# A change to a kernel

A Trainium2 kernel in raw Bass. Each change is traced through the code before it is run; then its result is given, and at the end why.

## The inputs

The reference program's inputs, by name, type and shape:

~~~text
L0_attn_x: float32 [4, 1024, 256]
L0_attn_Wq: float32 [16, 256, 64]
L0_attn_Wk: float32 [16, 256, 64]
L0_attn_Wv: float32 [16, 256, 64]
L0_attn_proj_w: float32 [256, 1024]
L0_attn_proj_b: float32 [256]
L0_ffn_w_gate: float32 [704, 256]
L0_ffn_w_up: float32 [704, 256]
L0_ffn_w_down: float32 [256, 704]
L0_c: float32 [4, 256]
L0_wmod: float32 [256, 1536]
~~~

## The kernel

This version passes the check below. Parts that the changes do not touch are left out, as marked.

~~~python
from contextlib import ExitStack
import concourse.bass as bass
from concourse import mybir
F32 = mybir.dt.float32
F32R = mybir.dt.float32r
BF16 = mybir.dt.bfloat16
I32 = mybir.dt.int32
ALU = mybir.AluOpType
ACT = mybir.ActivationFunctionType
AX = mybir.AxisListType
P = 128
B, T, E = 4, 1024, 256
H, D = 16, 64
HD = H * D
FF = 704
EC = E // P
PAIRS = B * T // P
KB = HD // P
# ... lines 19 to 25 stand in the diff
SLOTS = 4
UNITS = 10
NEG = -1e30
# ... lines 29 to 31 left out
    [(4, 512, 512, 0)], [(5, 640, 384, 0), (7, 896, 128, 384)], [(6, 768, 256, 0)],
]
UCOLS = [sum(s[2] for s in u) for u in UNIT]
# ... lines 35 to 46 stand in the diff
    def __add__(self, n):
        return Pair(self.half, self.c + n)
    def index(self):
        return self.half * 2 + self.c
    def at(self, per, more):
        return self.half * (2 * per) + (self.c * per + more)
    def at2(self, per, more):
        return self.half * per + (self.c // 2) * per + more
CONSTS = 7
def positive(value):
    return not isinstance(value, int) or value > 0
def in_register(eng, value):
    return value if isinstance(value, int) else eng.to_reg(value)
class Chain:
    def __init__(self, eng, sem, pair=None, per=0, at=0):
        self.eng, self.sem, self.pair, self.per, self.k = eng, sem, pair, per, at
    def link(self, ins, plain=None):
        self.k += 1
        ins.then_inc(self.sem, 1)
        at = self.k if self.pair is None else self.pair.at(self.per, self.k)
        if plain is not None:
            at = in_register(self.eng, at)
            self.eng.wait_ge(plain, CONSTS)
        self.eng.wait_ge(self.sem, at)
def adaln_block(nc, x, Wq, Wk, Wv, proj_w, proj_b, w_gate, w_up, w_down, c, wmod, out):
# ... lines 72 to 76 left out
    with ExitStack() as ctx:
# ... lines 78 to 87 left out
        gu_hi = sb("gu_hi", [P, EC, 2 * FF], F32R)
        gu_lo = sb("gu_lo", [P, EC, 2 * FF], F32R)
        wd_hi = sb("wd_hi", [P, FB, E], F32R)
        wd_lo = sb("wd_lo", [P, FB, E], F32R)
        q_st = sb("q_st", [P, 2, 2 * HD], F32R)
        k_st = sb("k_st", [P, 2, 2 * HD], F32R)
        q_mx = sb("q_mx", [D + 1, 2, 2 * HD], F32R)
        k_one = sb("k_one", [D + 1, 2, 2 * HD], F32R)
        VC = NT * (D + 1)
# ... lines 97 to 100 left out
        o_tok = area[:, SLOTS * 512 + 4 * VC:]
        v_tok = sb("v_tok", [P, 512])
        o_pos = sb("o_pos", [P, 2, 4, D])
        t_hi = sb("t_hi", [P, 512], F32R)
        t_lo = sb("t_lo", [P, 512], F32R)
        xs = sb("xs", [P, 2, E])
# ... lines 107 to 112 left out
        hq = sb("hq", [P, FF])
# ... lines 114 to 118 left out
        st1 = sb("st1", [P, 6])
        mv1 = sb("mv1", [P, 4])
# ... lines 121 to 131 left out
        pS = ps("pS", [P, 512])
        pF = [ps("pF0", [P, 512]), ps("pF1", [P, 512])]
        const_ok = sem("const_ok")
# ... lines 135 to 148 left out
        ln1 = sem("ln1")
# ... lines 150 to 154 left out
        qk_ok = sem("qk_ok")
        qkhi_ok = sem("qkhi_ok")
        qklo_ok = sem("qklo_ok")
# ... lines 158 to 179 left out
        post = sem("post")
# ... lines 181 to 184 left out
        gu_ok = sem("gu_ok")
        tanh_ok = sem("tanh_ok")
# ... lines 187 to 203 left out
        def prepared(n):
# ... lines 205 to 209 left out
            for bank, blocks in enumerate(TB[kind]):
                src = pF[bank][:, 0:len(blocks) * P].rearrange("p (k n) -> p k n", n=P)
                b0, b1 = blocks[0], blocks[-1] + 1
                hi, lo = {"PW": (pw_hi, pw_lo), "GU": (gu_hi, gu_lo), "WD": (wd_hi, wd_lo)}[kind]
# ... lines 214 to 216 left out
        def _(sp):
# ... lines 218 to 224 left out
            for r in range(PAIRS // B):
                sp.dma_start(mod_scr.rearrange("(b r) n -> b r n", b=B)[:, r, :],
                             area[0:B, 0:6 * E]).then_inc(rows_out, 16)
            sp.wait_ge(rows_out, 16 * (PAIRS // B))
            for n, (kind, i) in enumerate(CH):
# ... lines 230 to 233 left out
                if kind == "W":
                    w = (Wq, Wk, Wv)[i // EC].rearrange("h (c e) d -> c e h d", e=P)[i % EC]
                    srcs = [w[0:D], w[D:P]]
                    dst = s.rearrange("p (h d) -> p h d", h=H)
                elif kind == "GU":
# ... lines 239 to 244 left out
                    dst = s[:, 0:E]
                else:
                    w = (proj_w if kind == "PW" else w_down)[i * P:(i + 1) * P, :]
                    srcs = [w[0:D], w[D:P]]
                    dst = s[:, 0:w.shape[1]]
                for k in range(2):
                    sp.dma_start(dst[cuts[k]:cuts[k + 1]], srcs[k]).then_inc(in_w[n % 2], 16)
            def load_x(p):
                at = in_register(sp, p.at(1, -1))
                sp.wait_ge(const_ok, CONSTS)
                if positive(at):
                    sp.wait_ge(hT_ok, at)
                sp.dma_start(xs[:, p.par, :], x_t[p.index()]).then_inc(x_in[p.par], 16)
                at = in_register(sp, p.at(2, 0))
                sp.wait_ge(const_ok, CONSTS)
                if positive(at):
                    sp.wait_ge(mod1, at)
                sp.dma_start(rows1[:, :, :].rearrange("p r e -> p (r e)"),
                             mod_scr[p.index(), 0:2 * E].partition_broadcast(P)).then_inc(r1_in, 16)
            def load_post(p):
                at = in_register(sp, p.at(16, 0))
                sp.wait_ge(const_ok, CONSTS)
                if positive(at):
                    sp.wait_ge(y_out, at)
                sp.dma_start(xr[:, :], x_t[p.index()]).then_inc(xr_in, 16)
# ... lines 270 to 276 stand in the diff
                    sp.dma_start(k_st[D:P, p.par, :].bitcast(F32), k_st[0:D, p.par, :].bitcast(F32)).then_inc(dup_in, 16)
            def v_store(p, u):
                sp.wait_ge(vtok_ok, p.at(2, u + 1))
                sp.dma_start(v_scr[p.par, :, 512 * u:512 * u + 512], v_tok[:, :]).then_inc(v_out, 16)
            def v_load(p):
# ... lines 282 to 287 left out
                for g in range(2):
                    sp.dma_start(v_pos[:, p.par, g, :, 0:D],
                                 v_scr[p.par, D * g:D * g + D, :].rearrange(
                                     "(t a) (i d) -> (a i) t d", t=NT, d=D)).then_inc(v_in, 16)
            def m_copy(p, g):
                sp.wait_ge(mrow_ok, p.at(2, g + 1))
                sp.dma_start(q_mx[D:D + 1, p.par, HD * g:HD * g + HD].bitcast(F32), m_rows[:, :].bitcast(F32)).then_inc(m_in, 16)
            def o_store(p, g, ch):
                sp.wait_ge(o_ok, p.at(4, 2 * g + ch + 1))
                sp.dma_start(o_scr[p.par, D * g + 32 * ch:D * g + 32 * ch + 32, :].rearrange(
                    "(t a) (i d) -> (a i) t d", t=4, d=D), o_pos[:, ch, :, :]).then_inc(o_out[ch], 16)
# ... lines 299 to 305 stand in the diff
                    sp.wait_ge(o_out[1], at1)
                if positive(at2):
                    sp.wait_ge(post, at2)
                sp.dma_start(o_tok, o_scr[p.par]).then_inc(o_in, 16)
            def store_y(p):
                at = in_register(sp, p.at(POST_N, POST_OUT))
                sp.wait_ge(const_ok, CONSTS)
# ... lines 313 to 350 stand in the diff
        @block.gpsimd
        def _(pool):
            g = nc.gpsimd
            g.memset(ident[:, :], 0.0).then_inc(const_ok, 1)
            g.memset(ident_b[:, :], 0.0).then_inc(const_ok, 1)
            g.memset(mask_b[:, :], 0.0).then_inc(const_ok, 1)
            g.memset(mhalf[:, :], -0.5).then_inc(const_ok, 1)
            pool.wait_ge(const_ok, 4)
            for t in (ident, ident_b):
                g.affine_select(out=t[:, :], in_=t[:, :], compare_op=ALU.not_equal, fill=1.0, base=0,
                                pattern=[[-1, P]], channel_multiplier=1).then_inc(const_ok, 1)
            g.affine_select(out=mask_b[:, :], in_=mask_b[:, :], compare_op=ALU.is_ge, fill=NEG, base=0,
                            pattern=[[-1, P]], channel_multiplier=1).then_inc(const_ok, 1)
            pool.wait_ge(const_ok, 7)
            def layer_norm1(p):
                pool.wait_ge(ln1, p.at(4, 3))
                g.tensor_tensor(mv1[:, 3:4], mv1[:, 2:3], mhalf[:, :], ALU.pow).then_inc(rs1, 1)
                pool.wait_ge(ln1, p.at(4, 4))
                pool.wait_ge(r1_in, p.at(16, 16))
                v = xs[:, p.par, :]
                g.tensor_tensor(v, v, rows1[:, 1, :], ALU.mult).then_inc(mod1, 1)
                pool.wait_ge(mod1, p.at(2, 1))
                g.tensor_tensor(v, v, rows1[:, 0, :], ALU.add).then_inc(mod1, 1)
            def mask_diagonal(p, gr, u):
                at = in_register(pool, p.at(20, UNITS * gr + u + 1))
                pool.wait_ge(const_ok, CONSTS)
                if positive(at):
                    pool.wait_ge(exp_ok, at)
                n = len(UNIT[u])
# ... lines 380 to 393 stand in the diff
        @block.scalar
        def _(act):
            a = nc.scalar
            act.wait_ge(in_mod, 80)
            a.activation(cT[:, 1, :, :], cT[:, 0, :, :], ACT.Tanh, scale=0.5).then_inc(prep_act, 1)
            done = 0
            for n, (kind, i) in enumerate(CH):
                for k, (src, hi, lo) in enumerate(prepared(n)):
# ... lines 402 to 405 left out
                    a.copy(hi, src).then_inc(prep_hi, 1)
            def evac_hT(p):
                act.wait_ge(hT_ok, p.at(1, 1))
                if positive(p.at(2, 0)):
# ... lines 410 to 425 stand in the diff
                    act.wait_ge(v_out, p.at(32, 16 * u))
                a.copy(v_tok[:, :], pS[:, :]).then_inc(vtok_ok, 1)
            def evac_m(p, g):
                act.wait_ge(mT_ok, p.at(2, g + 1))
                if positive(p.at(32, 16 * g)):
                    act.wait_ge(m_in, p.at(32, 16 * g))
                a.copy(m_rows[:, :], mx[0:NT, 0:P]).then_inc(mrow_ok, 1)
            def exps(p, g, u):
# ... lines 434 to 437 left out
                a.activation(probs[:, k % SLOTS, 0:UCOLS[u]], sT[:, k % 2, 0:UCOLS[u]], ACT.Exp,
                             scale=SCALE).then_inc(exp_ok, 1)
            def evac_oT(p, u):
                act.wait_ge(oT_ok, p.at(2, u + 1))
                if u == 0:
                    if positive(p.at(2, 0)):
                        act.wait_ge(down_ok, p.at(2, 0))
                else:
                    act.wait_ge(proj_ok, p.at(2, 1))
                a.copy(t_hi[:, :], pF[0][:, :]).then_inc(oThi_ok, 1)
            def evac_h2T(p):
                act.wait_ge(h2T_ok, p.at(1, 1))
# ... lines 450 to 504 stand in the diff
            ch.link(v.scalar_tensor_tensor(cT[:, 2, :, :], cT[:, 1, :, :], 1.0, cT[:, 0, :, :], ALU.add, ALU.mult))
            ch.link(v.tensor_scalar(cT[:, 2, :, :], cT[:, 2, :, :], 0.5, None, ALU.mult))
            dve.wait_ge(prep_pe, 1)
            rows = area[0:B, 0:6 * E]
            for n, src in enumerate((sT[0:B, 0, :], sT[0:B, 1, :], mx[0:B, 0:512])):
# ... lines 510 to 521 left out
            for n, (kind, i) in enumerate(CH):
                if kind in ("GU", "WD"):
                    dve.wait_ge(in_w[n % 2], 32 * (n // 2 + 1))
                    w = E if kind == "GU" else FF
                    s = staged(n)[:, 0:w]
                    quantize(ch, s, s, o_tok[:, 0:w], s, 1e-12)
                for k, (src, hi, lo) in enumerate(prepared(n)):
# ... lines 529 to 558 stand in the diff
                    if positive(p.at(2, g - 1)):
                        dve.wait_ge(mT_ok, p.at(2, g - 1))
                src = mx[:, 512 * (t % 2):512 * (t % 2) + P * (t + 1)] if t < 4 else mx[:, 0:P * (t + 1)]
                v.tensor_reduce(m_col[:, g, t:t + 1], src, AX.X, ALU.max, negate=True).then_inc(mxr_ok, 1)
            def normalize(p, g, ch_):
                dve.wait_ge(pv_ok, p.at(20, UNITS * g + CHUNK_END[ch_] + 1))
                v.reciprocal(rden[:, :], po[:, :, D]).then_inc(rden_ok, 1)
                dve.wait_ge(rden_ok, p.at(4, 2 * g + ch_ + 1))
                if positive(p.at(32, 16 * g)):
                    dve.wait_ge(o_out[ch_], p.at(32, 16 * g))
                v.tensor_tensor(o_pos[:, ch_, :, :], po[:, :, 0:D],
                                rden[:, :].unsqueeze(2).to_broadcast([P, 4, D]), ALU.mult).then_inc(o_ok, 1)
# ... lines 571 to 577 stand in the diff
                dve.wait_ge(xr_in, p.at(16, 16))
                dve.wait_ge(r2_in, p.at(16, 16))
                ch.link(v.tensor_tensor(y, pF[1][:, 0:E], pb_row[:, :], ALU.add))
                ch.link(v.tensor_tensor(y, y, rows2[:, 0, :], ALU.mult))
                ch.link(v.tensor_tensor(xr[:, :], xr[:, :], y, ALU.add))
                ch.link(v.bn_stats(st2[:, :], xr[:, :]), plain=const_ok)
# ... lines 584 to 611 stand in the diff
                                ALU.subtract).then_inc(hqlo_ok, 1)
# ... lines 613 to 660 stand in the diff
            mm, tr = nc.tensor.matmul, nc.tensor.transpose
            pe.wait_ge(prep_dve, 2)
            pe.wait_ge(in_mod, 80)
            for n, dst in enumerate((sT[0:B, 0, :], sT[0:B, 1, :], mx[0:B, 0:512])):
                for k in range(EC):
# ... lines 666 to 668 left out
            pe.wait_ge(const_ok, 7)
            for n, (kind, i) in enumerate(CH):
# ... lines 671 to 674 left out
                else:
                    pe.wait_ge(prep_dve, MOD_STEPS + QUANT_OPS * (QCHUNKS.index(n) + 1))
# ... lines 677 to 685 left out
            def trans_h(p):
                pe.wait_ge(mod1, p.at(2, 2))
                if positive(p.at(2, 0)):
                    pe.wait_ge(vtok_ok, p.at(2, 0))
                for e in range(EC):
                    last = tr(pS[:, e * P:(e + 1) * P], xs[:, p.par, e * P:(e + 1) * P], ident[:, :])
                last.then_inc(hT_ok, 1)
            def three(dst, stat, mov, first, final):
                mm(dst, stat[0], mov[0], start=first, stop=False)
                mm(dst, stat[0], mov[1], start=False, stop=False)
                return mm(dst, stat[1], mov[0], start=False, stop=final)
# ... lines 697 to 716 stand in the diff
                    cols = slice(512 * u, 512 * u + 512)
                    last = three(pS[:, :], (h_hi[:, e, :], h_lo[:, e, :]),
                                 (w_hi[:, 2, e, cols], w_lo[:, 2, e, cols]), e == 0, e == EC - 1)
                last.then_inc(v_ok, 1)
# ... lines 721 to 727 stand in the diff
                    pe.wait_ge(mxr_ok, p.at(16, 8 * g + (t - 1 if t < 4 else t)))
                n = P * (t + 1)
                q = q_st[:, p.par, HD * g + P * t:HD * g + P * (t + 1)]
# ... lines 731 to 736 left out
            def trans_max(p, g):
                pe.wait_ge(mxr_ok, p.at(16, 8 * g + 8))
                tr(mx[0:NT, 0:P], m_col[:, g, :], ident[:, :]).then_inc(mT_ok, 1)
# ... lines 740 to 751 left out
            def values(p, g, u):
# ... lines 753 to 758 left out
                if u in DIAG:
                    pe.wait_ge(tri_ok, p.at(12, 6 * g + DIAG.index(u) + 1))
# ... lines 761 to 769 left out
            def trans_o(p, u):
# ... lines 771 to 780 left out
            def project_o(p, u):
                pe.wait_ge(oTlo_ok, p.at(2, u + 1))
                if u == 0:
                    if positive(p.at(POST_N, 0)):
                        pe.wait_ge(post, p.at(POST_N, 0))
                for k in range(4):
                    b = 4 * u + k
                    last = three(pF[1][:, 0:E], (t_hi[:, k * P:(k + 1) * P], t_lo[:, k * P:(k + 1) * P]),
                                 (pw_hi[:, b, :], pw_lo[:, b, :]), b == 0, b == KB - 1)
                last.then_inc(proj_ok, 1)
            def trans_h2(p):
                pe.wait_ge(post, p.at(POST_N, POST_Q2))
# ... lines 793 to 813 stand in the diff
                    m = P if b < FB - 1 else FLAST
                    last = tr(pF[0][0:m, k * P:(k + 1) * P], hq[:, b * P:b * P + m], ident[:, :])
# ... lines 816 to 875 stand in the diff
    import numpy as _np
    import concourse.bacc as _bacc
# ... lines 878 to 889 left out
~~~

## The check

Each version is built for the chip and then run in the instruction-level simulator with its race detector on. The run must end, and the outputs must be finite and agree with the reference within bounds. A version can fail by a data race, a semaphore race, a deadlock, NaN or inf, wrong values, a read of memory that it has not written, or a refusal by the build. The simulator fills memory that was never written with NaN and refuses most reads of bytes that still belong to an earlier tile. The race detector takes semaphore waits and drains, with what follows from them, as order. Queue order serves between TensorE's matmuls and transposes, except in the row-tile case below; on another engine it does not order a compute instruction's write after an earlier compute instruction's read, whatever the distance. It also counts as data races, when nothing orders them, two engines on one PSUM bank and 32-partition quadrant, reads included; two matmuls from different row tiles of one tiling mode into one bank and quadrant; and two Pool instructions in which different Q7 cores both read or both write the same 16 partitions, the cores being counted from each operand's start partition. A wait on an engine's compute instruction covers its earlier compute instructions. Most reads of SBUF or PSUM bytes last written under another tensor's name are refused, padding included.

## Change 1, to the kernel above

~~~diff
--- before.py
+++ after.py
@@ -19,7 +19,7 @@
 NT = 1024 // P
 FB = -(-FF // P)
 FLAST = FF - (FB - 1) * P
-ZH = FF // 2
+FH = [0, 3 * P, FF]
 BLK = 16
 LN_EPS = 1e-5
 SCALE = float(D) ** -0.5
@@ -35,12 +35,25 @@
 DIAG = [0, 1, 2, 7, 8, 9]
 CHUNK_END = [2, 9]
 QUANT_OPS = 10
-POST_Y, POST_X1, POST_VE = 2, 3, 6
+POST_VE = 6
 POST_H2 = 9
 POST_Q2 = POST_H2 + QUANT_OPS
 POST_Z = 2 + QUANT_OPS
 POST_OUT = POST_Q2 + 2 * POST_Z + 2
 POST_N = POST_OUT
+QK = 8
+MAX1 = [0, 0, 1, 2, 3, 4, 5, 6]
+MAX0 = [11, 11, 12, 13, 14, 15, 16, 17]
+TRANS_MAX1, TRANS_MAX0 = 7, 18
+PROJECT_QK = [0, 1, 2, 3, 4, 5, 6, 7]
+PROJECT_V = [9, 11]
+LN1, TRANS_H = 8, 18
+TRANS_O, PROJECT_O = [4, 5], [6, 8]
+RESIDUAL, QUANT_H2, TRANS_H2 = [9, 10], [10, 11], 12
+GATE, UP = [13, 15], [14, 16]
+HIDDEN = [[14, 15, 16], [17, 18, 19]]
+TRANS_HQ, DOWN = [18, 0], [19, 2]
+RESULT = 3
 class Pair:
     def __init__(self, half, c):
         self.half, self.c, self.par = half, c, c % 2
@@ -270,7 +283,7 @@
                 sp.dma_start(rows2[:, :, :].rearrange("p r e -> p (r e)"),
                              mod_scr[p.index(), 2 * E:6 * E].partition_broadcast(P)).then_inc(r2_in, 16)
             def dup(p, which):
-                sp.wait_ge(qkhi_ok, p.at(8, 4 + 4 * which))
+                sp.wait_ge(qkhi_ok, p.at(2 * QK, QK + QK * which))
                 if which == 0:
                     sp.dma_start(q_mx[0:D, p.par, :].bitcast(F32), q_st[0:D, p.par, :].bitcast(F32)).then_inc(dup_in, 16)
                 else:
@@ -299,7 +312,7 @@
             def o_load(p):
                 at0 = in_register(sp, p.at(32, 32))
                 at1 = in_register(sp, p.at(32, 32))
-                at2 = in_register(sp, p.at(POST_N, 0))
+                at2 = in_register(sp, p.at(POST_N, POST_Q2 + 2 * POST_Z - POST_N))
                 if positive(at0):
                     sp.wait_ge(o_out[0], at0)
                 if positive(at1):
@@ -313,38 +326,39 @@
                 if positive(at):
                     sp.wait_ge(post, at)
                 sp.dma_start(out_t[p.index()], xr[:, :]).then_inc(y_out, 16)
-            def step(p, att=True, nxt=True, nxt2=True, last=True):
-                if last:
-                    o_store(p + -1, 1, 1)
-                    load_post(p + -1)
-                    o_load(p + -1)
-                if nxt2:
-                    load_x(p + 2)
+            def step(p, att=True, nxt=True, nxt2=True, last=True, tail=True):
                 for s in range(2 * UNITS):
-                    if nxt:
-                        if s == 3:
-                            dup(p + 1, 0)
+                    if nxt2 and s == 0:
+                        load_x(p + 2)
+                    if last:
+                        if s == 1:
+                            o_store(p + -1, 1, 1)
+                        if s == 2:
+                            o_load(p + -1)
+                    if tail and s == RESULT + 1:
+                        store_y(p + -2)
+                    if nxt and s == PROJECT_QK[QK // 2 - 1] + 1:
+                        dup(p + 1, 0)
+                    if att:
                         if s == 5:
-                            dup(p + 1, 1)
-                        if s == 6:
-                            v_store(p + 1, 0)
-                        if s == 7:
-                            v_store(p + 1, 1)
-                        if s == 8:
-                            v_load(p + 1)
-                        if s == 19:
-                            m_copy(p + 1, 0)
+                            o_store(p, 0, 0)
+                        if s == TRANS_MAX1:
+                            m_copy(p, 1)
+                    if last and s == RESULT + 3:
+                        load_post(p + -1)
+                    if nxt and s == PROJECT_QK[QK - 1] + 1:
+                        dup(p + 1, 1)
+                    if nxt and s in PROJECT_V:
+                        v_store(p + 1, PROJECT_V.index(s))
+                    if nxt and s == PROJECT_V[1] + 2:
+                        v_load(p + 1)
                     if att:
-                        if s == 4:
-                            o_store(p, 0, 0)
-                        if s == 9:
-                            m_copy(p, 1)
-                        if s == 11:
+                        if s == 12:
                             o_store(p, 0, 1)
-                        if s == 14:
+                        if s == 15:
                             o_store(p, 1, 0)
-                if last:
-                    store_y(p + -1)
+                    if nxt and s == TRANS_MAX0:
+                        m_copy(p + 1, 0)
             load_x(Pair(0, 0))
             run(step, sp)
             sp.wait_ge(y_out, 16 * PAIRS)
@@ -380,14 +394,14 @@
                 v = probs[:, (2 * gr + u) % SLOTS, :].rearrange("p (a b) -> p a b", b=P)[:, 0:3 * n - 2:3, :]
                 g.affine_select(out=v, in_=v, compare_op=ALU.is_ge, fill=0.0, base=0,
                                 pattern=[[0, n], [1, P]], channel_multiplier=-1).then_inc(tri_ok, 1)
-            def step(p, att=True, nxt=True, nxt2=True, last=True):
+            def step(p, att=True, nxt=True, nxt2=True, last=True, tail=True):
                 for s in range(2 * UNITS):
                     if att and s % UNITS in DIAG:
                         mask_diagonal(p, s // UNITS, s % UNITS)
-                    if last and s == 9:
+                    if last and s == RESIDUAL[0]:
                         pool.wait_ge(post, (p + -1).at(POST_N, POST_VE))
                         g.tensor_tensor(mv2[:, 3:4], mv2[:, 2:3], mhalf[:, :], ALU.pow).then_inc(rs2, 1)
-                    if nxt2 and s == 17:
+                    if nxt2 and s == LN1:
                         layer_norm1(p + 2)
             layer_norm1(Pair(0, 0))
             run(step, pool)
@@ -410,16 +424,17 @@
                     act.wait_ge(v_ok, p.at(2, 0))
                 a.copy(h_hi[:, :, :], pS[:, 0:EC * P].rearrange("p (c n) -> p c n", c=EC)).then_inc(hhi_ok, 1)
             def evac_qk(p, u):
-                act.wait_ge(qk_ok, p.at(4, u + 1))
+                act.wait_ge(qk_ok, p.at(QK, u + 1))
                 if positive(p.at(20, -20)):
                     act.wait_ge(st_ok, p.at(20, -20))
                 if positive(p.at(32, -32)):
                     act.wait_ge(dup_in, p.at(32, -32))
-                dst = q_st if u < 2 else k_st
+                dst = q_st if u < QK // 2 else k_st
+                h = 2 * (u % (QK // 2))
                 for b in range(2):
                     o = dst[0:D, p.par, :].rearrange("d (t j b) -> d b j t", j=H // 2, b=2)
-                    a.copy(o[:, b, 4 * (u % 2):4 * (u % 2) + 4, :],
-                           pS[D * b:D * b + D, :].rearrange("d (j t) -> d j t", j=4)).then_inc(qkhi_ok, 1)
+                    a.copy(o[:, b, h:h + 2, :], pS[D * b:D * b + D, E * (u % 2):E * (u % 2) + E].rearrange(
+                        "d (j t) -> d j t", j=2)).then_inc(qkhi_ok, 1)
             def evac_v(p, u):
                 act.wait_ge(v_ok, p.at(2, u + 1))
                 if positive(p.at(32, 16 * u)):
@@ -450,55 +465,63 @@
                 a.copy(t_hi[:, 0:E], pF[0][:, 0:E]).then_inc(h2hi_ok, 1)
             def tanh_gate(p, z):
                 act.wait_ge(gu_ok, p.at(4, 2 * z + 1))
-                act.wait_ge(post, p.at(POST_N, POST_Q2 + POST_Z * z))
-                a.activation(o_tok[:, ZH:2 * ZH], pF[0][:, 0:ZH], ACT.Tanh, scale=0.5).then_inc(tanh_ok, 1)
+                a.activation(hq[:, FH[z]:FH[z + 1]], pF[0][:, 0:FH[z + 1] - FH[z]], ACT.Tanh,
+                             scale=0.5).then_inc(tanh_ok, 1)
             def evac_hqT(p, u):
                 act.wait_ge(hqT_ok, p.at(2, u + 1))
                 if u == 1:
                     act.wait_ge(down_ok, p.at(2, 1))
                 a.copy(t_hi[:, 0:3 * P], pF[0][:, 0:3 * P]).then_inc(hqhi_ok, 1)
-            def step(p, att=True, nxt=True, nxt2=True, last=True):
+            def step(p, att=True, nxt=True, nxt2=True, last=True, tail=True):
                 for s in range(2 * UNITS):
                     if att:
                         exps(p, s // UNITS, s % UNITS)
-                        if s == 9:
+                        if s == TRANS_MAX1:
                             evac_m(p, 1)
+                    if nxt and s == TRANS_MAX0:
+                        evac_m(p + 1, 0)
+                    if tail and s == TRANS_HQ[1]:
+                        evac_hqT(p + -2, 1)
+                    if last:
+                        if s == TRANS_O[0]:
+                            evac_oT(p + -1, 0)
+                        if s == PROJECT_O[0]:
+                            evac_oT(p + -1, 1)
+                        if s == TRANS_H2:
+                            evac_h2T(p + -1)
+                        if s in GATE:
+                            tanh_gate(p + -1, GATE.index(s))
+                        if s == TRANS_HQ[0]:
+                            evac_hqT(p + -1, 0)
                     if nxt:
-                        if s == 0:
-                            evac_hT(p + 1)
-                        if 1 <= s <= 4:
-                            evac_qk(p + 1, s - 1)
-                        if s in (5, 6):
-                            evac_v(p + 1, s - 5)
-                        if s == 19:
-                            evac_m(p + 1, 0)
-                    if last:
-                        if s in (5, 7):
-                            evac_oT(p + -1, s // 7)
-                        if s == 12:
-                            evac_h2T(p + -1)
-                        if s in (13, 15):
-                            tanh_gate(p + -1, s // 15)
-                        if s in (18, 19):
-                            evac_hqT(p + -1, s - 18)
+                        if s in PROJECT_QK:
+                            evac_qk(p + 1, PROJECT_QK.index(s))
+                        if s in PROJECT_V:
+                            evac_v(p + 1, PROJECT_V.index(s))
+                    if nxt2 and s == TRANS_H:
+                        evac_hT(p + 2)
+            evac_hT(Pair(0, 0))
             run(step, act)
         @block.vector
         def _(dve):
             v = nc.vector
-            def quantize(ch, src, n, cc, q, floor):
+            def quantize(ch, src, n, cc, q, floor, part=None):
                 nb = src.shape[1] // BLK
                 am, sc, rs = amax[:, 0:nb], qsc[:, 0:nb], qrs[:, 0:nb]
                 s3, n3, q3 = (t.rearrange("p (b k) -> p b k", k=BLK) for t in (src, n, q))
-                ch.link(v.tensor_reduce(am, s3, AX.X, ALU.max, apply_absolute_value=True))
-                ch.link(v.tensor_scalar(sc, am, 1.0 / 6.0, floor, ALU.mult, ALU.max))
-                ch.link(v.tensor_scalar(rs, sc, 1.0 + 2.0 ** -22, None, ALU.mult))
-                ch.link(v.reciprocal(rs, rs))
-                ch.link(v.tensor_tensor(n3, s3, rs.unsqueeze(2).to_broadcast([P, nb, BLK]), ALU.mult))
-                ch.link(v.tensor_scalar(cc.bitcast(I32), n.bitcast(I32), 0x7F800000, None, ALU.bitwise_and))
-                ch.link(v.tensor_scalar(cc, cc, 1.0, 1.5 * 2.0 ** 22, ALU.max, ALU.mult))
-                ch.link(v.tensor_tensor(n, n, cc, ALU.add))
-                ch.link(v.tensor_tensor(n, n, cc, ALU.subtract))
-                ch.link(v.tensor_tensor(q3, n3, sc.unsqueeze(2).to_broadcast([P, nb, BLK]), ALU.mult))
+                if part in (0, None):
+                    ch.link(v.tensor_reduce(am, s3, AX.X, ALU.max, apply_absolute_value=True))
+                if part in (1, None):
+                    ch.link(v.tensor_scalar(sc, am, 1.0 / 6.0, floor, ALU.mult, ALU.max))
+                    ch.link(v.tensor_scalar(rs, sc, 1.0 + 2.0 ** -22, None, ALU.mult))
+                    ch.link(v.reciprocal(rs, rs))
+                    ch.link(v.tensor_tensor(n3, s3, rs.unsqueeze(2).to_broadcast([P, nb, BLK]), ALU.mult))
+                if part in (2, None):
+                    ch.link(v.tensor_scalar(cc.bitcast(I32), n.bitcast(I32), 0x7F800000, None, ALU.bitwise_and))
+                    ch.link(v.tensor_scalar(cc, cc, 1.0, 1.5 * 2.0 ** 22, ALU.max, ALU.mult))
+                    ch.link(v.tensor_tensor(n, n, cc, ALU.add))
+                    ch.link(v.tensor_tensor(n, n, cc, ALU.subtract))
+                    ch.link(v.tensor_tensor(q3, n3, sc.unsqueeze(2).to_broadcast([P, nb, BLK]), ALU.mult))
             v.memset(k_one[D:D + 1, :, :].bitcast(F32), 1.0).then_inc(ones_ok, 1)
             ch = Chain(dve, prep_dve)
             dve.wait_ge(prep_act, 1)
@@ -529,30 +552,32 @@
                     dve.wait_ge(prep_hi, split_count(n) + k + 1)
                     v.tensor_tensor(lo, src, hi.bitcast(F32), ALU.subtract).then_inc(prep_lo, 1)
             v.memset(v_pos[:, :, :, :, D:D + 1], 1.0).then_inc(ones_ok, 1)
-            def layer_norm1(p):
+            def statistics1(p):
                 dve.wait_ge(x_in[p.par], p.at2(16, 16))
                 ch = Chain(dve, ln1, p, 4)
-                s = xs[:, p.par, :]
                 if positive(p.at(1, 0)):
                     dve.wait_ge(rs1, p.at(1, 0))
-                ch.link(v.bn_stats(st1[:, :], s), plain=const_ok)
+                ch.link(v.bn_stats(st1[:, :], xs[:, p.par, :]), plain=const_ok)
                 ch.link(v.bn_aggr(mv1[:, 0:2], st1[:, :]))
                 ch.link(v.tensor_scalar(mv1[:, 2:3], mv1[:, 1:2], LN_EPS, None, ALU.add))
+            def normalize1(p):
+                s = xs[:, p.par, :]
                 dve.wait_ge(rs1, p.at(1, 1))
-                ch.link(v.tensor_scalar(s, s, mv1[:, 0:1], mv1[:, 3:4], ALU.subtract, ALU.mult))
+                v.tensor_scalar(s, s, mv1[:, 0:1], mv1[:, 3:4], ALU.subtract, ALU.mult).then_inc(ln1, 1)
             def lo_hT(p):
                 dve.wait_ge(hhi_ok, p.at(1, 1))
                 v.tensor_tensor(h_lo[:, :, :], pS[:, 0:EC * P].rearrange("p (c n) -> p c n", c=EC),
                                 h_hi[:, :, :].bitcast(F32), ALU.subtract).then_inc(hlo_ok, 1)
             def lo_qk(p, u):
+                h = 2 * (u % (QK // 2))
                 for b in range(2):
-                    dve.wait_ge(qkhi_ok, p.at(8, 2 * u + b + 1))
-                    hi = (q_st if u < 2 else k_st)[0:D, p.par, :]
-                    lo = q_st[D:P, p.par, :] if u < 2 else k_one[0:D, p.par, :]
-                    hi, lo = (t.rearrange("d (t j b) -> d b j t", j=H // 2, b=2)[
-                        :, b, 4 * (u % 2):4 * (u % 2) + 4, :] for t in (hi, lo))
-                    v.tensor_tensor(lo, pS[D * b:D * b + D, :].rearrange("d (j t) -> d j t", j=4),
-                                    hi.bitcast(F32), ALU.subtract).then_inc(qklo_ok, 1)
+                    dve.wait_ge(qkhi_ok, p.at(2 * QK, 2 * u + b + 1))
+                    hi = (q_st if u < QK // 2 else k_st)[0:D, p.par, :]
+                    lo = q_st[D:P, p.par, :] if u < QK // 2 else k_one[0:D, p.par, :]
+                    hi, lo = (t.rearrange("d (t j b) -> d b j t", j=H // 2, b=2)[:, b, h:h + 2, :]
+                              for t in (hi, lo))
+                    v.tensor_tensor(lo, pS[D * b:D * b + D, E * (u % 2):E * (u % 2) + E].rearrange(
+                        "d (j t) -> d j t", j=2), hi.bitcast(F32), ALU.subtract).then_inc(qklo_ok, 1)
             def maxima(p, g, t):
                 dve.wait_ge(mx_ok, p.at(16, 8 * g + t + 1))
                 if t == 0:
@@ -571,7 +596,7 @@
             def lo_oT(p, u):
                 dve.wait_ge(oThi_ok, p.at(2, u + 1))
                 v.tensor_tensor(t_lo[:, :], pF[0][:, :], t_hi[:, :].bitcast(F32), ALU.subtract).then_inc(oTlo_ok, 1)
-            def residual_norm(p):
+            def residual(p):
                 ch = Chain(dve, post, p, POST_N, 0)
                 y = o_tok[:, 0:E]
                 dve.wait_ge(proj_ok, p.at(2, 2))
@@ -584,28 +609,34 @@
                 ch.link(v.bn_aggr(mv2[:, 0:2], st2[:, :]))
                 ch.link(v.tensor_scalar(mv2[:, 2:3], mv2[:, 1:2], LN_EPS, None, ALU.add))
                 assert ch.k == POST_VE
+            def norm2(p):
+                ch = Chain(dve, post, p, POST_N, POST_VE)
+                y = o_tok[:, 0:E]
                 dve.wait_ge(rs2, p.at(1, 1))
                 ch.link(v.tensor_scalar(y, xr[:, :], mv2[:, 0:1], mv2[:, 3:4], ALU.subtract, ALU.mult))
                 ch.link(v.tensor_tensor(y, y, rows2[:, 2, :], ALU.mult))
                 ch.link(v.tensor_tensor(y, y, rows2[:, 1, :], ALU.add))
                 assert ch.k == POST_H2
-            def quantize_h2(p):
-                ch = Chain(dve, post, p, POST_N, POST_H2)
+            def quantize_h2(p, half):
                 y = o_tok[:, 0:E]
-                quantize(ch, y, y, o_tok[:, E:2 * E], o_tok[:, 3 * E:4 * E], 1e-12)
-                assert ch.k == POST_Q2
+                at = POST_H2 + (0, 5)[half]
+                ch = Chain(dve, post, p, POST_N, at)
+                for part in ((0, 1), (2,))[half]:
+                    quantize(ch, y, y, o_tok[:, E:2 * E], o_tok[:, 3 * E:4 * E], 1e-12, part)
             def lo_h2T(p):
                 dve.wait_ge(h2hi_ok, p.at(1, 1))
                 v.tensor_tensor(t_lo[:, 0:E], pF[0][:, 0:E], t_hi[:, 0:E].bitcast(F32),
                                 ALU.subtract).then_inc(h2lo_ok, 1)
-            def hidden(p, z):
-                ch = Chain(dve, post, p, POST_N, POST_Q2 + POST_Z * z)
-                n, cc = o_tok[:, 0:ZH], o_tok[:, ZH:2 * ZH]
-                dve.wait_ge(tanh_ok, p.at(2, z + 1))
-                ch.link(v.scalar_tensor_tensor(n, cc, 1.0, pF[0][:, 0:ZH], ALU.add, ALU.mult))
-                dve.wait_ge(gu_ok, p.at(4, 2 * z + 2))
-                ch.link(v.tensor_tensor(n, n, pF[1][:, 0:ZH], ALU.mult))
-                quantize(ch, n, n, cc, hq[:, ZH * z:ZH * z + ZH], 2e-12)
+            def hidden(p, z, part):
+                ch = Chain(dve, post, p, POST_N, POST_Q2 + POST_Z * z + (0, 3, 7)[part])
+                w = FH[z + 1] - FH[z]
+                n, cc, q = o_tok[:, 0:w], o_tok[:, w:2 * w], hq[:, FH[z]:FH[z + 1]]
+                if part == 0:
+                    dve.wait_ge(tanh_ok, p.at(2, z + 1))
+                    ch.link(v.scalar_tensor_tensor(n, q, 1.0, pF[0][:, 0:w], ALU.add, ALU.mult))
+                    dve.wait_ge(gu_ok, p.at(4, 2 * z + 2))
+                    ch.link(v.tensor_tensor(n, n, pF[1][:, 0:w], ALU.mult))
+                quantize(ch, n, n, cc, q, 2e-12, part)
             def lo_hqT(p, u):
                 dve.wait_ge(hqhi_ok, p.at(2, u + 1))
                 v.tensor_tensor(t_lo[:, 0:3 * P], pF[0][:, 0:3 * P], t_hi[:, 0:3 * P].bitcast(F32),
@@ -613,48 +644,63 @@
             def result(p):
                 ch = Chain(dve, post, p, POST_N, POST_Q2 + 2 * POST_Z)
                 dve.wait_ge(down_ok, p.at(2, 2))
-                y = o_tok[:, 0:E]
+                y = hq[:, 0:E]
                 ch.link(v.tensor_tensor(y, pF[1][:, 0:E], rows2[:, 3, :], ALU.mult))
                 ch.link(v.tensor_tensor(xr[:, :], xr[:, :], y, ALU.add))
                 assert ch.k == POST_OUT
-            def step(p, att=True, nxt=True, nxt2=True, last=True):
+            def step(p, att=True, nxt=True, nxt2=True, last=True, tail=True):
                 for s in range(2 * UNITS):
                     if last and s == 1:
                         normalize(p + -1, 1, 1)
                     if att:
-                        if 1 <= s <= 8:
-                            maxima(p, 1, s - 1)
                         if s == 4:
                             normalize(p, 0, 0)
                         if s == 11:
                             normalize(p, 0, 1)
                         if s == 14:
                             normalize(p, 1, 0)
+                        for t in range(NT):
+                            if s == MAX1[t]:
+                                maxima(p, 1, t)
                     if nxt:
-                        if s == 0:
-                            lo_hT(p + 1)
-                        if 1 <= s <= 4:
-                            lo_qk(p + 1, s - 1)
-                        if 11 <= s <= 18:
-                            maxima(p + 1, 0, s - 11)
+                        for t in range(NT):
+                            if s == MAX0[t]:
+                                maxima(p + 1, 0, t)
+                    if tail:
+                        if s == TRANS_HQ[1]:
+                            lo_hqT(p + -2, 1)
+                        if s == RESULT:
+                            result(p + -2)
                     if last:
-                        if s in (5, 7):
-                            lo_oT(p + -1, s // 7)
-                        if s == 9:
-                            residual_norm(p + -1)
-                        if s == 10:
-                            quantize_h2(p + -1)
-                        if s == 12:
+                        if s == TRANS_O[0]:
+                            lo_oT(p + -1, 0)
+                        if s == PROJECT_O[0] + 1:
+                            lo_oT(p + -1, 1)
+                        if s == RESIDUAL[0]:
+                            residual(p + -1)
+                        if s == RESIDUAL[1]:
+                            norm2(p + -1)
+                        if s in QUANT_H2:
+                            quantize_h2(p + -1, QUANT_H2.index(s))
+                        if s == TRANS_H2:
                             lo_h2T(p + -1)
-                        if s in (14, 16):
-                            hidden(p + -1, s // 16)
-                        if s in (18, 19):
-                            lo_hqT(p + -1, s - 18)
-                        if s == 19:
-                            result(p + -1)
-                    if nxt2 and s == 17:
-                        layer_norm1(p + 2)
-            layer_norm1(Pair(0, 0))
+                        for z in range(2):
+                            if s in HIDDEN[z]:
+                                hidden(p + -1, z, HIDDEN[z].index(s))
+                        if s == TRANS_HQ[0]:
+                            lo_hqT(p + -1, 0)
+                    if nxt and s in PROJECT_QK:
+                        lo_qk(p + 1, PROJECT_QK.index(s))
+                    if nxt2:
+                        if s == LN1:
+                            statistics1(p + 2)
+                        if s == LN1 + 1:
+                            normalize1(p + 2)
+                        if s == TRANS_H:
+                            lo_hT(p + 2)
+            statistics1(Pair(0, 0))
+            normalize1(Pair(0, 0))
+            lo_hT(Pair(0, 0))
             run(step, dve)
         @block.tensor
         def _(pe):
@@ -697,20 +743,20 @@
             def project_qk(p, u):
                 if u == 0:
                     pe.wait_ge(hlo_ok, p.at(1, 1))
-                else:
-                    if positive(p.at(8, 2 * u)):
-                        pe.wait_ge(qklo_ok, p.at(8, 2 * u))
-                w = u // 2
-                for jj in range(4):
-                    j = 4 * (u % 2) + jj
+                if u >= 2:
+                    pe.wait_ge(qklo_ok, p.at(2 * QK, 2 * u - 2))
+                w = u // (QK // 2)
+                for jj in range(2):
+                    j = 2 * (u % (QK // 2)) + jj
+                    at = E * (u % 2) + jj * P
                     for e in range(EC):
-                        last = three(pS[:, jj * P:(jj + 1) * P],
+                        last = three(pS[:, at:at + P],
                                      (w_hi[:, w, e, j * P:(j + 1) * P], w_lo[:, w, e, j * P:(j + 1) * P]),
                                      (h_hi[:, e, :], h_lo[:, e, :]), e == 0, e == EC - 1)
                 last.then_inc(qk_ok, 1)
             def project_v(p, u):
                 if u == 0:
-                    pe.wait_ge(qklo_ok, p.at(8, 8))
+                    pe.wait_ge(qklo_ok, p.at(2 * QK, 2 * QK))
                 else:
                     pe.wait_ge(vtok_ok, p.at(2, 1))
                 for e in range(EC):
@@ -721,7 +767,7 @@
             def max_scores(p, g, t):
                 if t == 0:
                     pe.wait_ge(dup_in, p.at(32, 32))
-                    pe.wait_ge(qklo_ok, p.at(8, 8))
+                    pe.wait_ge(qklo_ok, p.at(2 * QK, 2 * QK))
                     if positive(p.at(2, g)):
                         pe.wait_ge(mrow_ok, p.at(2, g))
                 if t > 1:
@@ -793,21 +839,22 @@
                 for e in range(EC):
                     last = tr(pF[0][:, e * P:(e + 1) * P], o_tok[:, 3 * E + e * P:3 * E + (e + 1) * P], ident[:, :])
                 last.then_inc(h2T_ok, 1)
-            def gate_up(p, z):
+            def gate_up(p, z, w):
                 if z == 0:
                     pe.wait_ge(h2lo_ok, p.at(1, 1))
-                for w in range(2):
-                    if z == 1:
-                        pe.wait_ge(post, p.at(POST_N, POST_Q2 + 1 + w))
-                    for e in range(EC):
-                        cols = slice(FF * w + ZH * z, FF * w + ZH * z + ZH)
-                        last = three(pF[w][:, 0:ZH], (t_hi[:, e * P:(e + 1) * P], t_lo[:, e * P:(e + 1) * P]),
-                                     (gu_hi[:, e, cols], gu_lo[:, e, cols]), e == 0, e == EC - 1)
-                    last.then_inc(gu_ok, 1)
+                else:
+                    pe.wait_ge(post, p.at(POST_N, POST_Q2 + 1 + w))
+                n = FH[z + 1] - FH[z]
+                for e in range(EC):
+                    cols = slice(FF * w + FH[z], FF * w + FH[z + 1])
+                    last = three(pF[w][:, 0:n], (t_hi[:, e * P:(e + 1) * P], t_lo[:, e * P:(e + 1) * P]),
+                                 (gu_hi[:, e, cols], gu_lo[:, e, cols]), e == 0, e == EC - 1)
+                last.then_inc(gu_ok, 1)
             def trans_hq(p, u):
                 if u == 0:
+                    pe.wait_ge(post, p.at(POST_N, POST_Q2 + POST_Z + 1))
+                else:
                     pe.wait_ge(post, p.at(POST_N, POST_Q2 + 2 * POST_Z))
-                else:
                     pe.wait_ge(hqlo_ok, p.at(2, 1))
                 for k in range(3):
                     b = 3 * u + k
@@ -816,60 +863,74 @@
                 last.then_inc(hqT_ok, 1)
             def down(p, u):
                 pe.wait_ge(hqlo_ok, p.at(2, u + 1))
+                if u == 0:
+                    pe.wait_ge(post, p.at(POST_N, POST_Q2 + POST_Z + 2))
                 for k in range(3):
                     b = 3 * u + k
                     m = P if b < FB - 1 else FLAST
                     last = three(pF[1][:, 0:E], (t_hi[0:m, k * P:(k + 1) * P], t_lo[0:m, k * P:(k + 1) * P]),
                                  (wd_hi[0:m, b, :], wd_lo[0:m, b, :]), b == 0, b == FB - 1)
                 last.then_inc(down_ok, 1)
-            def step(p, att=True, nxt=True, nxt2=True, last=True):
+            def step(p, att=True, nxt=True, nxt2=True, last=True, tail=True):
                 for s in range(2 * UNITS):
                     if att:
                         scores(p, s // UNITS, s % UNITS)
+                        for t in range(NT):
+                            if s == MAX1[t]:
+                                max_scores(p, 1, t)
+                        if s == TRANS_MAX1:
+                            trans_max(p, 1)
                     if nxt:
-                        if s == 0:
-                            trans_h(p + 1)
-                        if 1 <= s <= 4:
-                            project_qk(p + 1, s - 1)
-                        if s in (5, 6):
-                            project_v(p + 1, s - 5)
-                        if 11 <= s <= 18:
-                            max_scores(p + 1, 0, s - 11)
-                        if s == 19:
+                        for t in range(NT):
+                            if s == MAX0[t]:
+                                max_scores(p + 1, 0, t)
+                        if s == TRANS_MAX0:
                             trans_max(p + 1, 0)
-                    if att:
-                        if 1 <= s <= 8:
-                            max_scores(p, 1, s - 1)
-                        if s == 9:
-                            trans_max(p, 1)
+                    if tail:
+                        if s == TRANS_HQ[1]:
+                            trans_hq(p + -2, 1)
+                        if s == DOWN[1]:
+                            down(p + -2, 1)
                     if last:
-                        if s in (5, 7):
-                            trans_o(p + -1, s // 7)
-                        if s in (6, 8):
-                            project_o(p + -1, s // 8)
-                        if s == 12:
+                        if s in TRANS_O:
+                            trans_o(p + -1, TRANS_O.index(s))
+                        if s in PROJECT_O:
+                            project_o(p + -1, PROJECT_O.index(s))
+                        if s == TRANS_H2:
                             trans_h2(p + -1)
-                        if s in (13, 15):
-                            gate_up(p + -1, s // 15)
-                        if s in (18, 19):
-                            trans_hq(p + -1, s - 18)
-                            down(p + -1, s - 18)
+                        if s in GATE:
+                            gate_up(p + -1, GATE.index(s), 0)
+                        if s in UP:
+                            gate_up(p + -1, UP.index(s), 1)
+                        if s == TRANS_HQ[0]:
+                            trans_hq(p + -1, 0)
+                        if s == DOWN[0]:
+                            down(p + -1, 0)
+                    if nxt:
+                        if s in PROJECT_QK:
+                            project_qk(p + 1, PROJECT_QK.index(s))
+                        if s in PROJECT_V:
+                            project_v(p + 1, PROJECT_V.index(s))
+                    if nxt2 and s == TRANS_H:
+                        trans_h(p + 2)
                     if s == 0:
                         if last:
                             values(p + -1, 1, 9)
                     elif att:
                         values(p, (s - 1) // UNITS, (s - 1) % UNITS)
+            trans_h(Pair(0, 0))
             run(step, pe)
 def run(step, eng):
-    step(Pair(0, -1), att=False, last=False)
-    step(Pair(0, 0), last=False)
-    step(Pair(0, 1))
+    step(Pair(0, -1), att=False, last=False, tail=False)
+    step(Pair(0, 0), last=False, tail=False)
+    step(Pair(0, 1), tail=False)
     with eng.Fori(1, PAIRS // 2 - 1) as half:
         step(Pair(half, 0))
         step(Pair(half, 1))
     step(Pair(0, PAIRS - 2), nxt2=False)
     step(Pair(0, PAIRS - 1), nxt=False, nxt2=False)
     step(Pair(0, PAIRS), att=False, nxt=False, nxt2=False)
+    step(Pair(0, PAIRS + 1), att=False, nxt=False, nxt2=False, last=False)
 _INS = ['L0_attn_x', 'L0_attn_Wq', 'L0_attn_Wk', 'L0_attn_Wv', 'L0_attn_proj_w', 'L0_attn_proj_b',
         'L0_ffn_w_gate', 'L0_ffn_w_up', 'L0_ffn_w_down', 'L0_c', 'L0_wmod']
 def kernel(**inputs):
~~~

### Trace

1. The diff, in order.
 - Constants: `ZH` becomes `FH = [0, 384, 704]`. `QK = 8` and the slot tables are new.
 - SP: `dup` counts become 8 and 16 of 16. `o_load` waits for `post` at offset -2. Steps are re-slotted, with a `tail` phase on `p + -2`.
 - Pool: slots move to `RESIDUAL[0]` and `LN1`.
 - ACT: `evac_qk` works on 256-column halves of `pS` (semaphores `qk_ok`, `qkhi_ok`). `tanh_gate` writes `hq`. `evac_hT(Pair(0, 0))` is added before the run.
 - DVE: `quantize` is split in parts and the first layer norm is cut in two. `lo_qk` reads 256-column halves. `hidden` has three parts and `result` uses `hq`.
 - PE: `project_qk` has eight units alternating between halves of `pS`. `gate_up`, `trans_hq` and `down` get new waits, and `trans_h(Pair(0, 0))` comes before the run.
 - `run`: `tail` flags and one more step at PAIRS + 1.

2. Constants. POST_H2 = 9, POST_Q2 = 19, POST_Z = 12, POST_OUT = 19 + 24 + 2 = 45 = POST_N. `hidden` links: part 0 from offset 0 does two links plus the reduce = 3. Part 1 does four links = 7. Part 2 does five links = 12. The offsets (0, 3, 7) agree. `quantize_h2`: half 0 does 1 + 4 = 5, half 1 starts at POST_H2 + 5 and does 5, reaching 19. These close.

3. `o_load` on `o_tok`. The wait is 45c - 2, meaning the previous pair reached 43 = POST_Q2 + 2 * POST_Z, the last `hidden` link. Does a later user of `o_tok` remain? `result` now writes `y = hq[:, 0:E]`, so no DVE user remains after 43. For pair 0 the value is -2 and `positive` skips the wait. This closes on the `y = hq[:, 0:E]` line.

4. `hq` reuse. `trans_hq(…, 1)` reads columns 384 to 703 in slot 0 of the next step, and `down(…, 1)` follows through `hqlo_ok`. `result` waits `down_ok` at 2 per pair before it overwrites columns 0:256. Block 0 to 2 transposes wait for POST_Q2 + 13, beyond the 12 that finish the first part of `hq`. The 384-column width gives `o_tok[:, w:2 * w]` an end at 768, inside the 1024 columns already used by `3 * E:4 * E`. No fault here.

5. Gate and down banks. `trans_hq(p, 0)` writes `pF[0]` after link 13 of the hidden chain, which is the last read of `pF[0]` for z = 1. `down(p, 0)` writes `pF[1]` after POST_Q2 + POST_Z + 2, the last read of `pF[1]`. The added wait in `down` closes this one.

6. Tail indices. `step(Pair(0, 1), tail=False)` leaves out index -1. `Pair(1, 0)` handles tail index 0. The final steps PAIRS and PAIRS + 1 handle PAIRS - 2 and PAIRS - 1, so `store_y` runs PAIRS times and `y_out` reaches 16 * PAIRS. `load_post(p + -1)` in slot 6 waits `y_out` at 16 per earlier pair, and `store_y(p + -2)` stands in slot 4, ahead of it on SP. There is no cycle.

7. `pS` in `project_qk`. `pS = ps("pS", [P, 512])` in fp32 is 512 * 4 = 2048 bytes per partition, which is one bank. Unit u writes `at = E * (u % 2) + jj * P`: u = 0 covers columns 0 to 255 and u = 1 columns 256 to 511. Both write all 128 partitions, so all four quadrants.

8. Waits, for pair 0 in the step of `Pair(0, -1)`, where only `nxt` and `nxt2` act:
 - u = 0: `pe.wait_ge(hlo_ok, p.at(1, 1))`, value 1.
 - u = 1: neither `if u == 0` nor `if u >= 2` holds, so no wait.
 - u = 2: `qklo_ok` >= 2 * 2 - 2 = 2, covering unit 0 only.
 - u = 7: `qklo_ok` >= 12, covering units 0 to 5.
 The removed line waited `2 * u`, which covered every earlier unit.

9. Does something else on PE hold u = 1? With `att=False`, `scores`, the group 1 `max_scores` and `values` are skipped. `MAX0` begins at slot 11, and `tail` and `last` are off. Between `project_qk(…, 0)` in slot 0 and `project_qk(…, 1)` in slot 1 PE issues nothing and waits for nothing.

10. The other side. ACT: `act.wait_ge(qk_ok, p.at(QK, u + 1))`, value 1, then `a.copy(...)` from `pS[D * b:D * b + D, 0:256]`. `qk_ok` reaches 1 as unit 0's last matmul ends, when PE goes straight into unit 1. So ACT reads partitions 0 to 63 of the bank while PE writes columns 256 to 511 in partitions 0 to 127 of the same bank. Columns are disjoint, but the Trainium skill's PSUM page says that collisions go by bank and 32-partition quadrant, and that disjoint columns of one bank still collide. The detector counts this too. No semaphore runs from that copy to unit 1's matmuls.

11. Could the disjoint halves be in different banks? No: the tensor is 2 KiB wide and `project_v` writes `pS[:, :]` with single 512-column matmuls, which must fit one bank. That question is settled by the shape.

12. Further pairs of the same kind. DVE `lo_qk(0)` reads partitions 0 to 63 after `qkhi_ok` >= 1, while PE writes unit 1. ACT `evac_qk(1)` needs only `qk_ok` >= 2 and `qkhi_ok` order, and may read partitions 0 to 63 during DVE's read of unit 0. Unit 3's matmuls wait `qklo_ok` >= 4, leaving unit 2's readers uncovered. It recurs for odd and even units through 7.

13. Would accumulation be wrong before that? Each `jj` group opens with `start` at e == 0 and ends before the next on PE, so cleared bits harm no open group. Values would stay right; the fault lies in ordering alone.

14. Ranking. The deadlock and value checks above close. The unordered PE write against the ACT read in `pS` occurs in the first step, unconditionally, in slots 0 and 1. It is expected to be reported as a data race before anything else.

Verdict before the run: it fails with a data race (chance of passing: 4 in 100).

### Result

The version failed with a data race.

~~~text
PsumBankConflict: PSUM bank conflict (core 0): Activation READ(pS) and the earlier PE WRITE(pS) both use PSUM bank 5, partitions 0-31, and nothing orders them: the earlier instruction is PE instruction #82 and engine Activation is only synchronized with PE instructions through #70.
Prior Instruction I-3927 :  PE Matmult out=[dt.float32@pS_set+384:[[512, 128], [1, 128]]] in=[dt.float32r@h_hi_set+128:[[256, 128], [1, 128]], dt.float32r@w_lo_set+1408:[[6144, 128], [1, 128]]] start_tensor_calc=False stop_tensor_calc=True tile_size=(128, 128) tile_position=(0, 0)  update:S[qk_ok]++1
Current Instruction I-916 : ACT TensorCopy wait:S[qk_ok]>=1 out=[dt.float32r@q_st_set:[[4096, 64], [2, 2], [16, 128]]] in=[dt.float32@pS_set:[[512, 64], [1, 256]]]  update:S[qkhi_ok]++1
~~~

## Trying a fix

Steps 8 to 10 found this fault: `PE instruction #82` is unit 1's last matmul at `pS_set+384`, while Activation, reading unit 0 after `S[qk_ok]>=1`, is synchronized only through #70. A repair needs unit u's matmuls after both `lo_qk` reads of unit u - 1, also separating step 12's reader pairs.

~~~diff
--- before.py
+++ after.py
@@ -744,6 +744,6 @@
                 if u == 0:
                     pe.wait_ge(hlo_ok, p.at(1, 1))
-                if u >= 2:
-                    pe.wait_ge(qklo_ok, p.at(2 * QK, 2 * u - 2))
+                if u >= 1:
+                    pe.wait_ge(qklo_ok, p.at(2 * QK, 2 * u))
                 w = u // (QK // 2)
                 for jj in range(2):
~~~

Each `lo_qk` follows its `a.copy`, so a count of 2 * u clears the bank of both readers before unit u writes, and `evac_qk(u)` comes after that. The eight units stay in slots 0 to 7; each awaited count comes from the slot before, so no cycle appears. The risk is a second fault in the re-slotted tail, `hidden` or `o_load`, partly behind left-out lines; their printed waits close on recount. Chance of passing: 85 in 100.

The patched version passed the check.

The pass confirms that the wait for `2 * u` orders unit u after both readers of unit u - 1, and it shows no second fault; the patched version was not run on a chip. The patch cures the fault. It gives up the overlap of one unit's matmuls with the reads of the unit before: the halves of `pS` still alternate, but only one is in use at a time. No other printed place needs mending.

## Why change 1 failed

The rule that decides the case stands in the check's text and in the Trainium skill's PSUM page: two engines are kept apart by bank and 32-partition quadrant, not by address. Before the change, the `else` branch waited for `2 * u` from unit 1 on, so each unit wrote the bank only after all readers of the unit before. The order is missing on a chip too. When the accesses overlap, the page gives `PSUM_COLLISION`, status 1004 and mostly wrong data for the reader (not run).

The trace in hindsight. The forecast was right; steps 8 to 10 decided it.

Step 13, "Values would stay right", holds for accumulation bits; on a chip the PSUM rule of collisions applies, and colliding reads mostly return wrong data. Step 1, "slots move to `RESIDUAL[0]`": that value is 9, the slot the Pool code already had. Step 1 also gives `gate_up` new waits, but it keeps the old ones, `h2lo_ok` for `z == 0` and `POST_Q2 + 1 + w` for `z == 1`. Step 12 names "`qkhi_ok` order" for `evac_qk(1)`, but `evac_qk` has no wait on `qkhi_ok`; it only increments it.

The ACT-against-DVE reads of step 12 were not reported. The patched version removes them, since the next unit's matmuls wait for both DVE reads. Its pass also fits the closings of steps 2 to 6 in the simulator, with their slots and counts unchanged.

To carry over. When a PSUM tile of one bank is split into column halves for double buffering, check that any two engines that touch the same 32-partition quadrant of that bank are still ordered, whichever half each one uses. That holds for a matmul against the other half's ACT and DVE reads, and for an ACT read against a DVE read.
